# A change to a kernel

A Trainium2 kernel in raw Bass. Each change is traced through the code before it is run; then its result is given, and at the end why.

## The inputs

The reference program's inputs, by name, type and shape:

~~~text
L0_attn_x: float32 [1, 2048, 128]
L0_attn_W_disp: float32 [128, 256]
L0_attn_W_val: float32 [128, 128]
L0_attn_rel_pos_emb: float32 [64, 16]
L0_attn_W_strain: float32 [16, 16]
L0_attn_W_pos: float32 [16, 16]
L0_attn_W_bond: float32 [16, 1]
L0_attn_W_dmg: float32 [16, 16]
L0_attn_b_dmg: float32 [16]
L0_attn_W_dmg_out: float32 [16, 1]
L0_attn_b_dmg_out: float32 [1]
L0_attn_W_cproj: float32 [128, 128]
L0_ffn_m1: float32 [128, 64]
L0_ffn_m2: float32 [64, 8, 64]
L0_ffn_mb: float32 [8, 64]
L0_ffn_w1: float32 [128, 8, 64]
L0_ffn_w2: float32 [64, 8, 128]
L0_ffn_b2: float32 [128]
L1_attn_in_proj_w: float32 [512, 128]
L1_attn_out_proj_w: float32 [128, 256]
L1_attn_conv_w_f: float32 [256, 4]
L1_attn_conv_b_f: float32 [256]
L1_attn_x_proj_w_f: float32 [40, 256]
L1_attn_dt_proj_w_f: float32 [256, 8]
L1_attn_dt_proj_b_f: float32 [256]
L1_attn_A_log_f: float32 [256, 16]
L1_attn_D_f: float32 [256]
L1_attn_conv_w_r: float32 [256, 4]
L1_attn_conv_b_r: float32 [256]
L1_attn_x_proj_w_r: float32 [40, 256]
L1_attn_dt_proj_w_r: float32 [256, 8]
L1_attn_dt_proj_b_r: float32 [256]
L1_attn_A_log_r: float32 [256, 16]
L1_attn_D_r: float32 [256]
L1_ffn_Wg: float32 [128, 128]
L1_ffn_bg: float32 [128]
L1_ffn_We: float32 [8, 128, 128]
L1_ffn_be: float32 [8, 128]
L2_attn_in_proj_w: float32 [384, 128]
L2_attn_in_proj_b: float32 [384]
L2_attn_out_proj_w: float32 [128, 128]
L2_attn_out_proj_b: float32 [128]
L2_attn_Qp_w: float32 [64, 128]
L2_attn_Qp_b: float32 [64]
L2_attn_Kp_w: float32 [64, 128]
L2_attn_Kp_b: float32 [64]
L2_attn_Vp_w: float32 [128, 128]
L2_attn_Vp_b: float32 [128]
L2_attn_lam: float32 []
L2_attn_ff1_w: float32 [512, 128]
L2_attn_ff1_b: float32 [512]
L2_attn_ff2_w: float32 [128, 512]
L2_attn_ff2_b: float32 [128]
L2_attn_ln1_g: float32 [128]
L2_attn_ln1_b: float32 [128]
L2_attn_ln2_g: float32 [128]
L2_attn_ln2_b: float32 [128]
L2_ffn_w1_w: float32 [512, 128]
L2_ffn_w1_s: float32 [512]
L2_ffn_w2_w: float32 [512, 128]
L2_ffn_w2_s: float32 [512]
L2_ffn_h1_w: float32 [512, 512]
L2_ffn_h1_s: float32 [512]
L2_ffn_h2_w: float32 [512, 512]
L2_ffn_h2_s: float32 [512]
L2_ffn_w3_w: float32 [128, 512]
L2_ffn_w3_s: float32 [128]
L3_attn_w_qkv: float32 [384, 128]
L3_attn_w_o: float32 [128, 128]
L3_ffn_w_gate: int32 [384, 128]
L3_ffn_w_up: int32 [384, 128]
L3_ffn_w_down: int32 [128, 384]
~~~

## The kernel

This version passes the check below. Parts that the changes do not touch are left out, as marked.

~~~python
from contextlib import ExitStack
import concourse.bass as bass
from concourse import mybir
P = 128
T = 2048
TB = T // P
C = 128
CH = 512
NCH = T // CH
F32 = mybir.dt.float32
BF16 = mybir.dt.bfloat16
I32 = mybir.dt.int32
# ... lines 13 to 18 left out
        self.eng, self.sem, self.n, self.base = eng, sem, 0, 0
# ... lines 20 to 23 left out
    def enter(self, i, per, first=0):
# ... lines 25 to 32 left out
    def sb(self, name, shape, dt=F32):
        return self.ctx.enter_context(self.nc.sbuf_tensor(f"{self.tag}_{name}", shape, dt))
    def sem(self, name):
        return self.ctx.enter_context(self.nc.semaphore(f"{self.tag}_{name}"))
class Shared:
    pass
def setup_shared(nc, ctx, g, x_dram):
# ... lines 40 to 42 left out
    g.ident = r.sb("ident", [P, P])
# ... lines 44 to 48 left out
    g.ps = ctx.enter_context(nc.psum_tensor("ps", [P, 8 * CH], F32))
    g.x_loaded = [r.sem("x_loaded%d" % q) for q in range(NCH)]
    zeroed, ready = r.sem("ident_zeroed"), r.sem("consts_ready")
    with nc.Block() as block:
        @block.sync
        def _(sp):
            rows = x_dram.rearrange("a (b p) c -> p (a b) c", p=P)
# ... lines 56 to 73 left out
    def __init__(self, g, sem, bn=None, mv=None):
        self.bn, self.mv = g.bn if bn is None else bn, g.mv if mv is None else mv
        self.sem, self.n = sem, 0
# ... lines 77 to 86 left out
def layernorm_transpose(nc, g, tag, load=None, src=None, affine=None, natural=None, transposed=True, known=False):
    src = g.X if src is None else src
    with ExitStack() as ctx:
# ... lines 90 to 97 left out
        steps, var_ready, std_ready = r.sem("steps"), r.sem("var_ready"), r.sem("std_ready")
# ... lines 99 to 102 left out
        with nc.Block() as block:
# ... lines 104 to 141 left out
            def _(act):
# ... lines 143 to 145 left out
                for b in range(1, TB, 2):
                    act.activation(xn[:, b, :], src[:, b, :], ACT.Identity, bias=nm[:, b:b + 1], scale=rs[:, b:b + 1]).then_inc(norm_act, 1)
                for q in range(0, NCH if transposed else 0, 2):
                    act.wait_ge(tr_ready, q + 1)
                    act.copy(g.hT[:, q * CH:(q + 1) * CH], g.ps[:, q * CH:(q + 1) * CH]).then_inc(ht_ready, 1)
# ... lines 151 to 159 left out
class RowScale:
# ... lines 161 to 180 left out
    def by_act(self, act, dst, src, b):
        act.activation(dst[:, b, :], src[:, b, :], ACT.Identity, bias=self.nm[:, b:b + 1], scale=self.rs[:, b:b + 1]).then_inc(self.by_scalar, 1)
    def by_dve(self, dve, dst, src, b):
        return dve.tensor_scalar(dst[:, b, :], src[:, b, :], self.mv[:, b, 0:1], self.rs[:, b:b + 1], ALU.subtract, ALU.mult)
class LayerNorm:
    def __init__(self, nc, g, ctx, tag, load, first_bank, known=False):
        r = Room(nc, ctx, tag)
        self.g, self.load, self.at = g, load, first_bank * CH
# ... lines 189 to 193 left out
        self.steps, self.var_ready, self.std_ready, self.scale_ready = r.sem("steps"), r.sem("var_ready"), r.sem("std_ready"), r.sem("scale_ready")
# ... lines 195 to 212 left out
    def copy(self, eng, fn, q):
        eng.wait_ge(self.turned, q + 1)
        fn(self.g.hT[:, q * CH:(q + 1) * CH], self.g.ps[:, self.at + q * CH:self.at + (q + 1) * CH]).then_inc(self.copied[q % 2], 1)
    def scalar(self, act):
# ... lines 217 to 219 left out
        for b in range(1, TB, 2):
            act.activation(self.xn[:, b, :], self.g.X[:, b, :], ACT.Identity, bias=self.nm[:, b:b + 1], scale=self.rs[:, b:b + 1]).then_inc(self.norm[1], 1)
# ... lines 222 to 224 left out
    def vector(self, dve, meanwhile=None, x_loaded=None, between=None):
        step = Steps(dve, self.steps)
# ... lines 227 to 246 left out
        for b in range(0, TB, 2):
            dve.tensor_scalar(self.xn[:, b, :], self.g.X[:, b, :], self.mv[:, b, 0:1], rs[:, b:b + 1], ALU.subtract, ALU.mult).then_inc(self.norm[0], 1)
# ... lines 249 to 252 left out
def bond_attention(nc, g, I):
    NH, HS, BD, W = 16, 8, 16, 64
# ... lines 255 to 263 left out
    MOVED = 2
# ... lines 265 to 267 left out
    with ExitStack() as ctx:
        r = Room(nc, ctx, "l0a")
        A = r.sb("A", [P, 2, 2, PAD + T])
# ... lines 271 to 273 left out
        wv = r.sb("wv", [C, C])
# ... lines 275 to 284 left out
        with ExitStack() as ctx2:
# ... lines 286 to 296 left out
            def load(sp, s):
                n = 0
                def ld(dst, src):
                    nonlocal n
                    n += 1
                    sp.dma_start(dst, src, allow_slow_non_contiguous=True).then_inc(s, 16)
# ... lines 303 to 442 left out
        def window(s):
            p, q, hf, dg, k, n = place(s)
            first = A[:, hf, k, q * CH + 16 * dg + n + 1:q * CH + 16 * dg + n + 2]
            return bass.AP(first.tensor, first.offset, [list(first.ap[0]), [4, 4], [1, CH]])
        with nc.Block() as block:
# ... lines 448 to 573 left out
            def _(dve):
# ... lines 575 to 602 left out
                def subtract_max(p, b):
# ... lines 604 to 614 left out
                    dve.tensor_tensor(E[:, b, :, :], raw_l, mx[:, b, :].unsqueeze(1).broadcast_to([P, W, HH]),
                                      ALU.subtract).then_inc(emptied, 1)
# ... lines 617 to 641 left out
                def tail(w, off):
                    q, hf = divmod(w, 2)
# ... lines 644 to 667 left out
                for s in range(NT):
# ... lines 669 to 680 left out
                    for c in range(4):
                        d = 16 * dg + 4 * c + n
                        ins = dve.scalar_tensor_tensor(out[:, c, :], src[:, c, :], pos[:, d:d + 1], bank(1), ALU.add, ALU.subtract)
# ... lines 684 to 728 left out
            def _(pool):
                def a_of_t_sbuf(p):
                    q, hf = divmod(p, 2)
# ... lines 732 to 735 left out
                    pool.tensor_tensor(atb_moved[:, MOVED + p % 2 * CH:MOVED + (p % 2 + 1) * CH], at, by, ALU.subtract).then_inc(atb_moved_ready, 1)
                    pool.tensor_tensor(atb[:, p % 2, :], at, by, ALU.subtract).then_inc(atb_ready, 1)
                for s in range(NT):
# ... lines 739 to 748 left out
                    pool.tensor_tensor(out, window(s), a_of_t_for_pool(p, s).unsqueeze(1).broadcast_to([P, 4, CH]),
                                       ALU.subtract).then_inc(diff_pool, 1)
            @block.scalar
            def _(act):
# ... lines 753 to 755 left out
                def tanh(gi):
# ... lines 757 to 759 left out
                    act.activation(th[:, gi % 2, :], bank(2), ACT.Tanh, bias=hb[:, :], scale=0.5).then_inc(tanh_done, 1)
# ... lines 761 to 811 left out
def masked_ffn(nc, g, I, ahead):
# ... lines 813 to 815 left out
    with ExitStack() as ctx:
# ... lines 817 to 839 left out
        lr_ps, lr_sb, const, steps = r.sem("lr_in_psum"), r.sem("lr_copied"), r.sem("const_ready"), r.sem("steps")
# ... lines 841 to 844 left out
        with nc.Block() as block:
# ... lines 846 to 861 left out
            def _(pe):
# ... lines 863 to 874 left out
                def back(b):
# ... lines 876 to 880 left out
                    for k in range(KC):
                        mm = pe.transpose(g.ps[:, (4 + b % 2) * CH + k * P:(4 + b % 2) * CH + (k + 1) * P], mid[:, b % 2, k * P:(k + 1) * P], g.ident[:, :])
                    mm.then_inc(tr, 1)
                def last(b):
# ... lines 885 to 890 left out
                    pe.matmul(y, g.ident[:, :], g.X[:, b, :], start=True, stop=False)
# ... lines 892 to 911 left out
            def _(act):
                early_root(act, g)
                for q in range(NCH):
                    act.wait_ge(lr_ps, q + 1)
                    act.copy(lr[0:DL, q * CH:(q + 1) * CH], g.ps[0:DL, (4 + q) * CH:(5 + q) * CH]).then_inc(lr_sb, 1)
                for b in range(TB + 1):
                    if b < TB:
# ... lines 919 to 921 left out
                        act.copy(midT[:, b % 2, :], g.ps[:, (4 + b % 2) * CH:(5 + b % 2) * CH]).then_inc(mt, 1)
                    if b:
                        act.wait_ge(yps, b)
                        act.copy(g.X[:, b - 1, :], g.ps[:, (6 + (b - 1) % 2) * CH:(6 + (b - 1) % 2) * CH + C]).then_inc(xad, 1)
            @block.vector
            def _(dve):
                step = Steps(dve, steps)
# ... lines 929 to 958 left out
                    if b:
                        pick(b - 1)
                    if b >= 4:
                        statistics(b - 4)
                for b in range(TB - 3, TB):
                    statistics(b)
DI, NS, KW, R1 = 256, 16, 4, 8
HV = DI // P
DIRS = ("f", "r")
PADT = KW - 1
NB = 2 * NS
class MambaWeights:
    def __init__(self, nc, ctx, I):
        r = Room(nc, ctx, "l1w")
        self.I, self.n, self.loads = I, 0, r.sem("weights_loaded")
        self.win = r.sb("win", [C, 2 * DI])
        self.wout = r.sb("wout", [P, HV, C])
        self.cw = r.sb("cw", [P, 2, HV, KW])
# ... lines 977 to 983 stand in the diff
            self.n += 1
            sp.dma_start(dst, src, allow_slow_non_contiguous=True).then_inc(self.loads, 16)
        I = self.I
        ld(self.win[:, :], I["L1_attn_in_proj_wT"])
        ld(self.wout[:, :, :], I["L1_attn_out_proj_wT"].rearrange("(h p) c -> p h c", p=P))
        for i, d in enumerate(DIRS):
            ld(self.cw[:, i, :, :], I[f"L1_attn_conv_w_{d}"].rearrange("(h p) k -> p h k", p=P))
            ld(self.cb[:, i, :], I[f"L1_attn_conv_b_{d}"].rearrange("(h p) -> p h", p=P))
# ... lines 992 to 998 stand in the diff
def ffn_and_mamba(nc, g, I):
    with ExitStack() as ctx:
        weights = MambaWeights(nc, ctx, I)
        masked_ffn(nc, g, I, weights)
        clear_semaphores(nc)
        mamba(nc, g, weights)
def mamba(nc, g, weights):
    R = R1
    MOVED = 2
    win, wout, cw, cb, wx, wdt = weights.win, weights.wout, weights.cw, weights.cb, weights.wx, weights.wdt
    bdt, Al, Dp = weights.bdt, weights.A, weights.D
    with ExitStack() as ctx:
        r = Room(nc, ctx, "l1a")
        xc = r.sb("xc", [P, 2, HV, T])
        dt = r.sb("dt", [P, 2, HV, T])
        dtx = r.sb("dtx", [P, 2 * HV * T + 2 * MOVED])[:, MOVED:MOVED + 2 * HV * T].rearrange("p (i h t) -> p i h t", i=2, h=HV)
        U = r.sb("U", [P, HV, T])
        bcd = nc.dram_tensor("l1a_bc", [2, NB, T], F32, kind="Internal").ap()
        layernorm_transpose(nc, g, "ln2", None, known=True)
        TH = T // 2
        NBS = 3
        Bs = r.sb("Bs", [P, NBS, TH])
        b_loaded = [r.sem("b_loaded%d" % k) for k in range(NBS)]
        sz = xc[:, 0, :, :]
        with ExitStack() as ctx1:
            r1 = Room(nc, ctx1, "l1p")
# ... lines 1025 to 1036 stand in the diff
            skipd, zps, diag = r1.sem("skip_done"), r1.sem("z_in_psum"), r1.sem("skip_weights_ready")
            def v_at(i, h):
                return (h if i == 0 else 1 - h) * T
            with nc.Block() as block:
                @block.sync
# ... lines 1042 to 1054 stand in the diff
                @block.tensor
                def _(pe):
                    for h in range(HV):
                        for q in range(NCH):
# ... lines 1059 to 1140 stand in the diff
                        act.activation(e[i][:, h, :], e[i][:, h, :], ACT.Exp, scale=-1.0).then_inc(ed, 1)
# ... lines 1142 to 1166 stand in the diff
                        act.wait_ge(zps, h + 1)
                        act.wait_ge(dtd, HV)
                        act.wait_ge(skipd, HV)
                        act.activation(sz[:, h, :], g.ps[:, h * T:(h + 1) * T], ACT.Silu)
                @block.vector
                def _(dve):
                    step = Steps(dve, steps)
                    dve.memset(xi[:, :, 0:PADT], 0.0)
# ... lines 1175 to 1182 stand in the diff
                        for k in range(1, KW):
                            ins = dve.scalar_tensor_tensor(xc[:, i, h, :], xi[:, h, at[k]:at[k] + T], cw[:, i, h, k:k + 1], xc[:, i, h, :],
                                                           ALU.mult, ALU.add)
                            if k < KW - 1:
# ... lines 1187 to 1193 stand in the diff
                        dve.wait_ge(ed, n + 1)
# ... lines 1195 to 1227 stand in the diff
        NCS, NDB, NHC = 4, 5, 4
        EVERY, LAG = 2, 2
        with ExitStack() as ctx2:
            r2 = Room(nc, ctx2, "l1s")
            Cs = r2.sb("Cs", [P, NCS, TH])
            db = r2.sb("dBx", [P, NDB, TH])
            hc = r2.sb("hc", [P, NHC, TH])
            state = r2.sb("state", [P, 2, SPG])
            hs = r2.sb("h_for_pool", [P, 2 * TH + 2 * MOVED])[:, MOVED:MOVED + 2 * TH].rearrange("p (k t) -> p k t", k=2)
            c_loaded = [r2.sem("c_loaded%d" % k) for k in range(NCS)]
            dad, dbd, scd, saved = r2.sem("dA_done"), r2.sem("dBx_done"), r2.sem("scan_done"), r2.sem("state_saved")
            weighed, weighed_pool = r2.sem("weighed"), r2.sem("weighed_by_pool")
            accd, y_read = r2.sem("accumulated"), r2.sem("y_read")
            gated, yps, xad = r2.sem("gated"), r2.sem("y_in_psum"), r2.sem("x_added")
            row_stats = Statistics(g, r2.sem("row_stats"))
            def place(m):
                gr, rest = divmod(m, SPG)
                n, h = divmod(rest, HV)
                i, half = ((0, 0), (0, 1), (1, 1), (1, 0))[gr]
# ... lines 1247 to 1256 left out
            def saved_up_to(m):
                gr, rest = divmod(m, SPG)
# ... lines 1259 to 1266 left out
            with nc.Block() as block:
                @block.sync
                def _(sp):
                    for k in range(M // HV):
                        gr, i, half, n, h = place(HV * k)
                        at = slice(half * TH, (half + 1) * TH)
                        if k >= NBS:
                            sp.wait_ge(dbd, HV * (k - NBS + 1))
                            sp.dma_start(Bs[:, k % NBS, :], bcd[i, n, at].unsqueeze(0).broadcast_to([P, TH])).then_inc(b_loaded[k % NBS], 16)
                        if k >= NCS:
                            wait_weighed(sp, HV * (k - NCS + 1))
                        sp.dma_start(Cs[:, k % NCS, :], bcd[i, NS + n, at].unsqueeze(0).broadcast_to([P, TH])).then_inc(c_loaded[k % NCS], 16)
                @block.gpsimd
                def _(pool):
                    def spread(m):
# ... lines 1282 to 1286 left out
                        pool.tensor_tensor(db[:, m % NDB, :], dtx[:, i, h, half * TH:(half + 1) * TH], Bs[:, k % NBS, :],
# ... lines 1288 to 1301 left out
                def _(act):
                    for m in range(M):
# ... lines 1304 to 1308 left out
                        if m >= 2 and place(m - 2)[0] % 2 == 0:
                            act.wait_ge(scd, m - 1)
                            act.copy(*last_of(m - 2)).then_inc(saved, 1)
# ... lines 1312 to 1314 left out
                        if m == SPG + 3:
                            for k in range(HV):
                                act.wait_ge(accd, SPG - HV + k + 1)
                                act.copy(U[:, k, 0:TH], g.ps[:, (4 + 2 * k) * CH:(6 + 2 * k) * CH]).then_inc(y_read, 1)
                    early_root(act, g)
                @block.tensor
                def _(pe):
                    def seed(gr, half, h):
                        for q in range(2):
                            at = slice(half * TH + q * CH, half * TH + (q + 1) * CH)
                            y = g.ps[:, (4 + 2 * h + q) * CH:(5 + 2 * h + q) * CH]
                            if gr != 2:
                                pe.matmul(y, g.ident[:, :], U[:, h, at], start=True, stop=False)
                            if gr >= 2:
                                pe.matmul(y, win[:, h * P:(h + 1) * P], xc[:, 1, h, at], start=False, stop=False)
                    for m in range(M):
# ... lines 1331 to 1341 left out
                        for q in range(2):
                            mm = pe.matmul(g.ps[:, (4 + 2 * h + q) * CH:(5 + 2 * h + q) * CH], g.ident[:, :],
# ... lines 1344 to 1359 left out
                def _(dve):
                    def scan(m):
                        gr, i, half, n, h = place(m)
                        view = slice(None, None, -1) if i else slice(None)
                        first = 0.0 if gr % 2 == 0 else state[:, i, n * HV + h:n * HV + h + 1]
# ... lines 1365 to 1372 left out
                        dve.tensor_tensor_scan(to[:, view], hpair(m)[:, view], db[:, m % NDB, view], first,
# ... lines 1374 to 1402 left out
def gated_experts(nc, g, I, ahead):
    E = 8
    ROUND = 12582912.0
    with ExitStack() as ctx:
# ... lines 1407 to 1433 left out
        const, steps, lps, expd, hot = r.sem("const_ready"), r.sem("steps"), r.sem("logits_in_psum"), r.sem("exp_done"), r.sem("expert_known")
# ... lines 1435 to 1443 left out
        with nc.Block() as block:
# ... lines 1445 to 1464 left out
            def _(pe):
                ln.tensor(pe)
                ln.loaded(pe)
                def logits(q):
# ... lines 1469 to 1476 left out
                    mm.then_inc(lps, 1)
# ... lines 1478 to 1487 left out
                def transposes(q):
# ... lines 1489 to 1491 left out
                    for b in range(4):
                        mm = pe.transpose(g.ps[0:E, 2 * CH + b * P:2 * CH + (b + 1) * P], oh[:, 4 * q + b, :], g.ident[:, :])
                    mm.then_inc(otr, 1)
                def bias(q):
# ... lines 1496 to 1506 left out
                for q in range(NCH):
                    transposes(q)
                    experts(4 * q + 2)
                    bias(q)
# ... lines 1511 to 1516 left out
            def _(act):
                ln.scalar(act)
                def exps(q):
# ... lines 1520 to 1522 left out
                    for b in range(4 * q, 4 * q + 4):
                        act.activation(ex[:, q % 2, b % 4, :], logits_at(b), ACT.Exp, bias=nmx[:, b:b + 1], accum_out=se[:, b:b + 1]).then_inc(expd, 1)
                def onehot_copy(q):
# ... lines 1526 to 1528 left out
                    act.copy(ohT[:, q % 2, :], g.ps[0:E, 2 * CH:3 * CH]).then_inc(ocp, 1)
                def bias_copy(q):
# ... lines 1531 to 1533 left out
                    act.copy(acc[:, q % 2, :, :].rearrange("p b c -> p (b c)"), g.ps[:, 3 * CH:4 * CH]).then_inc(bcp, 1)
# ... lines 1535 to 1552 left out
            def _(dve):
                ln.vector(dve)
                step = Steps(dve, steps)
                def gate_max(q):
                    part = slice(4 * q, 4 * q + 4)
                    dve.wait_ge(lps, q + 1)
                    step(dve.tensor_reduce(mx[:, part], g.ps[:, (q % 2) * CH:(q % 2 + 1) * CH].rearrange("p (b c) -> p b c", c=C), AX, ALU.max))
                    step(dve.tensor_scalar(nmx[:, part], mx[:, part], -1.0, None, ALU.mult))
# ... lines 1561 to 1569 left out
                def gate_hot(q):
                    part = slice(4 * q, 4 * q + 4)
                    step(dve.tensor_scalar(fl[:, :], px[:, :], -0.125, C / 8 - 0.4375, ALU.mult, ALU.add))
                    step(dve.tensor_scalar(fl[:, :], fl[:, :], ROUND, None, ALU.add))
                    step(dve.tensor_scalar(fl[:, :], fl[:, :], ROUND, None, ALU.subtract))
                    step(dve.scalar_tensor_tensor(px[:, :], fl[:, :], 8.0, px[:, :], ALU.mult, ALU.add))
                    dve.tensor_tensor(oh[:, part, :], pri[:, 0:E].unsqueeze(1).broadcast_to([P, 4, E]), px[:, :].unsqueeze(2).broadcast_to([P, 4, E]),
                                      ALU.is_equal).then_inc(hot, 1)
                    dve.wait_ge(hot, q + 1)
                def probability(q):
                    part = slice(4 * q, 4 * q + 4)
                    dve.wait_ge(expd, 4 * q + 4)
                    dve.reciprocal(pr[:, part], se[:, part]).then_inc(probd, 1)
# ... lines 1583 to 1616 left out
NH, HS = 16, 8
# ... lines 1618 to 1620 left out
QC = 1024
# ... lines 1622 to 1626 left out
HB = TB // 2
def head_prepare(nc, g, ctx, tag, wqkv, bias, q_scale, k_scale, early):
# ... lines 1629 to 1640 left out
    def rows_of(sp, i, hg, dst, cols, sem):
        heads = slice(hg * 4 * HS, (hg + 1) * 4 * HS)
        for a in range(3):
            for b in range(3):
                rows = slice((3 * a + b) * HS, (3 * a + b + 1) * HS)
                sp.dma_start(dst[rows], parts[i, (a, b)[i], heads, cols].rearrange("(h e) t -> e h t", e=HS)).then_inc(sem, 16)
    def stack_q(sp, hg, qc, sem, guard=True):
# ... lines 1648 to 1654 left out
    def stack_k(sp, hg, slot, sem, cols=slice(0, T)):
# ... lines 1656 to 1672 left out
    with ExitStack() as ctx1:
        r1 = Room(nc, ctx1, tag + "p")
# ... lines 1675 to 1687 left out
        qps, qcp, steps, split = r1.sem("qk_in_psum"), r1.sem("qk_copied"), r1.sem("steps"), r1.sem("split")
        k_stored, q_stored = [r1.sem("k_stored0"), r1.sem("k_stored1")], [r1.sem("q_stored0"), r1.sem("q_stored1")]
        vps, vcp, onesd, ones_in = r1.sem("v_in_psum"), r1.sem("v_copied"), r1.sem("ones_ready"), r1.sem("ones_stacked")
        squared, selr, nps, kmd = r1.sem("squared"), r1.sem("head_rows"), r1.sem("norms_in_psum"), r1.sem("kmax_done")
        krow, krd, kcol, kcd = r1.sem("kmax_in_row"), r1.sem("kmax_row_ready"), r1.sem("kmax_in_column"), r1.sem("kmax_column_ready")
        und, umd, urow, flagged = r1.sem("guard_done"), r1.sem("guard_max_done"), r1.sem("guard_max_in_row"), r1.sem("flag_ready")
        gsplit, gstored = r1.sem("guard_split"), r1.sem("guard_stored")
        sps, mxd, tr, split2, mst = r1.sem("scores_in_psum"), r1.sem("max_done"), r1.sem("max_transposed"), r1.sem("max_split"), r1.sem("max_stored")
        gstk = r1.sem("group_stacked")
        GROUP = 16 * 9 * (NQ + 1)
        HB = TB // NQ
# ... lines 1699 to 1707 left out
        def split_guard(dve, step, done):
# ... lines 1709 to 1711 left out
            dve.tensor_tensor(mp[:, 2, :], mT[:, :], mp[:, 1, :], ALU.subtract).then_inc(done, 1)
        def store_guard(sp, done, stored):
            sp.wait_ge(done, 1)
            for c in range(NCH):
                sp.dma_start(mparts[:, :, c * CH:(c + 1) * CH].rearrange("a h t -> h a t"), mp[32 * c:32 * c + NH, :, :]).then_inc(stored, 16)
            sp.wait_ge(stored, 16 * NCH)
        with nc.Block() as block:
# ... lines 1719 to 1730 left out
            def _(pe):
# ... lines 1732 to 1744 left out
                pe.matmul(g.ps[0:1, 0:P], km[:, 0:1], g.ident[:, :], start=True, stop=True).then_inc(krow, 1)
# ... lines 1746 to 1751 left out
                mm.then_inc(vps, 1)
                pe.wait_ge(umd, 1)
                pe.matmul(g.ps[0:1, 0:P], km[:, 2:3], g.ident[:, :], start=True, stop=True).then_inc(urow, 1)
# ... lines 1755 to 1775 left out
            def _(act):
# ... lines 1777 to 1805 left out
                if bias is None:
                    act.wait_ge(vps, 1)
                    act.copy(Va[:, :, :, 0:HS].rearrange("p b h e -> p (b h) e"),
                             g.ps[:, T:2 * T].rearrange("p (b h e) -> p (b h) e", b=TB, e=HS)).then_inc(vcp, 1)
            @block.vector
            def _(dve):
                step = Steps(dve, steps)
                def parts_of(m):
# ... lines 1814 to 1816 left out
                    dve.tensor_tensor(pt[:, m, 2, :], f32[:, m, :], pt[:, m, 1, :], ALU.subtract).then_inc(split, 1)
# ... lines 1818 to 1839 left out
                if bias is None:
                    dve.wait_ge(vcp, 1)
                else:
                    dve.wait_ge(vps, 1)
                    dve.tensor_tensor(Va[:, :, :, 0:HS], g.ps[:, T:2 * T].rearrange("p (b h e) -> p b h e", b=TB, e=HS),
                                      bias[2].rearrange("p (h e) -> p h e", e=HS).unsqueeze(1).broadcast_to([P, TB, NH, HS]), ALU.add).then_inc(vcp, 1)
                    dve.wait_ge(vcp, 1)
# ... lines 1847 to 1863 left out
            def _(sp):
# ... lines 1865 to 1867 left out
                def store(m, stored):
                    i, q = which(m)
                    sp.wait_ge(split, was_split(m))
                    sp.dma_start(parts[i, :, :, q * CH:(q + 1) * CH].rearrange("a p t -> p a t"), pt[:, m, :, :]).then_inc(stored, 16)
# ... lines 1872 to 1939 left out
        mm = pe.matmul(g.ps[32 * j:32 * j + HS + 1, ACC + c * CH:ACC + (c + 1) * CH],
                       hd.Va[:, kt, hg * 4 + j, :], pT[:, (4 * n + j) % NPT, c * CH:(c + 1) * CH],
                       start=(kt == 0), stop=(kt == TB - 1))
# ... lines 1943 to 1979 left out
def head_attention(nc, g, tag, wqkv, bias, q_scale, k_scale, out_scale, wo, OT):
    with ExitStack() as ctx:
# ... lines 1982 to 1993 left out
        steps, azero, kept, back = r3.sem("steps"), r3.sem("acc_zeroed"), r3.sem("sums_stored"), [r3.sem("sums_loaded0"), r3.sem("sums_loaded1")]
# ... lines 1995 to 2013 left out
        with nc.Block() as block:
# ... lines 2015 to 2089 left out
            def _(sp):
                hd.stack_first(sp)
                hd.stack_second(sp)
                for seg in range(NSEG - 1):
# ... lines 2094 to 2103 left out
                    rows = slice(hg * 4 * HS, (hg + 1) * 4 * HS)
                    sp.dma_start(OT[rows, cols], sums[hg * 4:hg * 4 + 4, 0:HS, cols]).then_inc(back[seg % 2], 16)
                    sp.dma_start(den[rows, qc, :], sums[hg * 4:hg * 4 + 4, HS:HS + 1, cols].broadcast_to([4, HS, QC])).then_inc(back[seg % 2], 16)
            @block.scalar
            def _(act):
# ... lines 2109 to 2119 left out
                act.copy(OT[LAST_ROWS, QC:QC + CH], g.ps[LAST_ROWS, 4 * CH:5 * CH]).then_inc(last_ready[0], 1)
            @block.vector
            def _(dve):
# ... lines 2123 to 2141 left out
                def finish(seg):
                    hg, qc = divmod(seg, NQ)
                    rows, cols = slice(hg * 4 * HS, (hg + 1) * 4 * HS), slice(qc * QC, (qc + 1) * QC)
# ... lines 2145 to 2159 left out
                for c in range(2):
                    dve.wait_ge(turned, c + 1)
                    rows = g.ps[:, (2 + c) * CH:(3 + c) * CH].rearrange("p (b j e) -> p b j e", b=4, j=4)
# ... lines 2163 to 2184 left out
def find_cut(dve, step, E, kk, R, drain):
    ITERS, NB = 6, HB
    AIM = kk - 4.4
    SPREAD = 90.0
    at, lo, hi, w, d, st, mv, Z, sd, u, v, ok, cut, need, junk = R.at, R.lo, R.hi, R.w, R.d, R.st, R.mv, R.Z, R.sd, R.u, R.v, R.ok, R.cut, R.need, R.rest
# ... lines 2190 to 2261 left out
def keep_by_bisection(dve, step, E, kk, room, kept):
    ITERS = 31
    lo, hi, mid, cnt, need, up, dn, tie, rank = room
    junk = rank
    def count(at):
# ... lines 2267 to 2293 left out
class DualWeights:
    QS = 8 ** -0.5
    def __init__(self, nc, ctx, I):
        r = Room(nc, ctx, "l2w")
        R = 64
        self.I, self.n, self.R, self.loads = I, 0, R, r.sem("weights_loaded")
        self.sc = r.sb("sc", [P, 2])
        self.wo = r.sb("wo", [C, C])
        self.rows = r.sb("rows", [P, 7, C])
        self.wp = r.sb("wp", [C, 2, 2 * R])
        self.bp = r.sb("bp", [P, 2])
        self.wv = r.sb("wv", [C, C])
# ... lines 2306 to 2309 left out
        self.scaled, self.exped, self.one_more = r.sem("bias_scaled"), r.sem("exp_of_lam"), r.sem("one_more")
        self.shares, self.weighed = r.sem("shares_ready"), r.sem("bias_weighed")
    def load(self, sp):
        def ld(dst, src, slow=False):
            self.n += 1
            sp.dma_start(dst, src, allow_slow_non_contiguous=slow).then_inc(self.loads, 16)
        I, R = self.I, self.R
        ld(self.lam[:, 0:1], I["L2_attn_lam"].rearrange("(p a) -> p a", a=1).broadcast_to([P, 1]), True)
        ld(self.bqk[:, :], I["L2_attn_in_proj_b"][0:2 * C].rearrange("(i p) -> p i", p=P), True)
        for copy in range(2):
# ... lines 2320 to 2350 left out
def dual_attention(nc, g, I, weights):
    R, DFF = 64, 512
    K = DFF // P
    KEEP = max(1, int(T * 0.2))
    HSEG = NSEG // 2
    with ExitStack() as ctx:
# ... lines 2357 to 2359 left out
        sc, wo, rows, wp, bp, wv = weights.sc, weights.wo, weights.rows, weights.wp, weights.bp, weights.wv
        w, bqk, bv = weights.w, weights.bqk, weights.bv
        with ExitStack() as ctxh:
# ... lines 2363 to 2378 left out
            for half in range(2):
                blocks = range(half * HB, (half + 1) * HB)
                with ExitStack() as ctx2:
# ... lines 2382 to 2386 left out
                    qps, vps, vcp = r2.sem("qk_in_psum"), r2.sem("v_in_psum"), r2.sem("v_copied")
                    qcp, kcp = r2.sem("q_and_even_k_copied"), r2.sem("odd_k_copied")
                    sps, hmx, mxd, exd, vst = r2.sem("scores_in_psum"), r2.sem("half_max_done"), r2.sem("max_done"), r2.sem("exp_done"), r2.sem("v_stored")
                    with nc.Block() as block:
# ... lines 2391 to 2429 left out
                        def _(act):
                            def q_copy(q):
                                act.activation(qs[:, q * CH:(q + 1) * CH], g.ps[:, T + q * CH:T + (q + 1) * CH], ACT.Identity,
                                               bias=bp[:, 0:1], scale=R ** -0.5).then_inc(qcp, 1)
# ... lines 2434 to 2469 left out
                with ExitStack() as ctx34:
# ... lines 2471 to 2473 left out
                    with ExitStack() as ctx3:
                        r3 = Room(nc, ctx3, f"l2x{half}")
                        pT = r3.sb("pT", [P, NPT, QC])
                        S.at, S.lo, S.hi, S.w, S.d = [r3.sb(nm, [P, 2, HB]) for nm in ("at", "lo", "hi", "width", "move")]
# ... lines 2478 to 2480 left out
                        steps, fsteps, gsteps, kept, found = r3.sem("steps"), r3.sem("fast_steps"), r3.sem("general_steps"), r3.sem("rows_kept"), r3.sem("rest_found")
                        found_high = r3.sem("rest_found_and_port_free")
                        okd, okin, flagged = r3.sem("rows_ok"), r3.sem("ok_in_row"), r3.sem("flagged")
                        first = half * HSEG
# ... lines 2485 to 2546 left out
                    with ExitStack() as ctx4:
# ... lines 2548 to 2555 left out
                        summed, steps, fin = r4.sem("rows_summed"), r4.sem("steps"), r4.sem("sparse_done")
# ... lines 2557 to 2559 left out
                        with nc.Block() as block:
# ... lines 2561 to 2619 left out
                            def _(dve):
# ... lines 2621 to 2641 left out
                                def add_dense(q):
                                    dve.wait_ge(yps, q + 1)
                                    part = dense[:, 4 * q:4 * q + 4, :]
# ... lines 2645 to 2665 left out
        with ExitStack() as ctx4:
# ... lines 2667 to 2669 left out
            loaded, steps = r4.sem("ff_loaded"), r4.sem("steps")
# ... lines 2671 to 2678 left out
            with nc.Block() as block:
# ... lines 2680 to 2735 left out
                def _(dve):
                    step = Steps(dve, steps)
                    def copy(q):
                        dve.wait_ge(turned, q + 1)
                        dve.tensor_copy(g.hT[:, q * CH:(q + 1) * CH], g.ps[:, T + q * CH:T + (q + 1) * CH]).then_inc(ht_dve, 1)
# ... lines 2741 to 2802 left out
        sl = r.sb("silu", [P, 2, CH])
# ... lines 2804 to 2917 left out
        sl = r.sb("silu", [P, 2, CH])
# ... lines 2919 to 2976 left out
    S = T
# ... lines 2978 to 2989 left out
def store_output(nc, g, out):
    with ExitStack() as ctx:
        r = Room(nc, ctx, "out")
        stored = r.sem("stored")
# ... lines 2994 to 3005 left out
def build_program(nc, I, out, layers=LAYERS):
# ... lines 3007 to 3038 left out
    I = {k[3:]: nc.dram_tensor(k, a.shape, mybir.dt.from_np(a.dtype), kind="ExternalInput").ap() for k, a in arrays.items()}
# ... lines 3040 to 3043 left out
~~~

## The check

Each version is built for the chip and then run in the instruction-level simulator with its race detector on. The run must end, and the outputs must be finite and agree with the reference within bounds. A version can fail by a data race, a semaphore race, a deadlock, NaN or inf, wrong values, a read of memory that it has not written, or a refusal by the build. The simulator fills memory that was never written with NaN and refuses most reads of bytes that still belong to an earlier tile.

## Change 1, to the kernel above

~~~diff
--- before.py
+++ after.py
@@ -977,7 +977,7 @@
         columns = r.sb("columns", [P, 3, 2, HV])
         self.cb, self.bdt, self.D = columns[:, 0, :, :], columns[:, 1, :, :], columns[:, 2, :, :]
         self.wx = r.sb("wx", [P, 2, HV, NB + R1])
-        self.wdt = r.sb("wdt", [R1, 2, DI])
+        self.wdt = r.sb("wdt", [P, 2, DI])
         self.A = r.sb("A", [P, 2, HV, NS])
     def load(self, sp):
         def ld(dst, src):
@@ -992,7 +992,8 @@
             xw = I[f"L1_attn_x_proj_w_{d}T"].rearrange("(h p) k -> p h k", p=P)
             ld(self.wx[:, i, :, 0:NB], xw[:, :, R1:R1 + NB])
             ld(self.wx[:, i, :, NB:], xw[:, :, 0:R1])
-            ld(self.wdt[:, i, :], I[f"L1_attn_dt_proj_w_{d}T"])
+            for q in range(NCH):
+                ld(self.wdt[32 * q:32 * q + R1, i, :], I[f"L1_attn_dt_proj_w_{d}T"])
             ld(self.bdt[:, i, :], I[f"L1_attn_dt_proj_b_{d}"].rearrange("(h p) -> p h", p=P))
             ld(self.A[:, i, :, :], I[f"L1_attn_A_log_{d}"].rearrange("(h p) n -> p h n", p=P))
             ld(self.D[:, i, :], I[f"L1_attn_D_{d}"].rearrange("(h p) -> p h", p=P))
@@ -1025,12 +1026,14 @@
             xi = r1.sb("xi", [P, HV, PADT + T + PADT])
             ef = r1.sb("e", [P, HV, T])
             u = r1.sb("u", [P, HV, T])
-            wxT = r1.sb("wxT", [R, 2, HV, P])
-            wv = r1.sb("wv", [P, 2, HV, DI])
-            bc = [dt[0:NB, 1, 0, :], dt[0:NB, 1, 1, :]]
+            taps = r1.sb("taps", [P, KW, P])
+            low = dt[:, 1, 1, 0:2 * CH].rearrange("p (i t) -> p i t", i=2)
+            bc = dt[:, 1, 0, 0:2 * CH].rearrange("p (i t) -> p i t", i=2)
             e = [ef[:, :, :], xi[:, :, 0:T]]
+            SILU = {(0, 0): 1, (1, 0): 2, (0, 1): 3, (1, 1): 4}
+            CONV = ((0, 0), (0, 1), (1, 1))
             xps, xcp, convd, sil = r1.sem("x_in_psum"), r1.sem("x_copied"), r1.sem("conv_done"), r1.sem("silu_done")
-            wtr, wtc, wvp, wvc = r1.sem("wx_transposed"), r1.sem("wxT_copied"), r1.sem("wv_in_psum"), r1.sem("wv_copied")
+            tapd, convp, lps, lcp = r1.sem("taps_ready"), r1.sem("conv_in_psum"), r1.sem("low_rows_in_psum"), r1.sem("low_rows_copied")
             bcps, bccp, vps, vcp = r1.sem("bc_in_psum"), r1.sem("bc_copied"), r1.sem("v_in_psum"), r1.sem("v_copied")
             ed, ud, ld_, steps, relud, dtd = r1.sem("exp_done"), r1.sem("u_done"), r1.sem("ln_done"), r1.sem("steps"), r1.sem("relu_done"), r1.sem("dt_done")
             aready, stored = r1.sem("a_exp"), [r1.sem("bc_stored0"), r1.sem("bc_stored1")]
@@ -1042,13 +1045,16 @@
                 def _(sp):
                     for i in range(2):
                         sp.wait_ge(bccp, i + 1)
-                        sp.dma_start(bcd[i], bc[i]).then_inc(stored[i], 16)
-                        sp.wait_ge(stored[i], 16)
+                        for q in range(NCH):
+                            sp.dma_start(bcd[i, :, q * CH:(q + 1) * CH], bc[32 * q:32 * q + NB, i, :]).then_inc(stored[i], 16)
+                        sp.wait_ge(stored[i], 16 * NCH)
                         if i == 0:
                             for k in range(NBS):
                                 sp.dma_start(Bs[:, k, :], bcd[0, k, 0:TH].unsqueeze(0).broadcast_to([P, TH])).then_inc(b_loaded[k], 16)
                 @block.gpsimd
                 def _(pool):
+                    for k in range(KW):
+                        pool.tensor_tensor(taps[:, k, :], g.ident[:, :], cw[:, 1, 0, k:k + 1].broadcast_to([P, P]), ALU.mult).then_inc(tapd, 1)
                     pool.wait_ge(xps, HV)
                     for h in range(HV):
                         pool.tensor_tensor(win[:, h * P:(h + 1) * P], g.ident[:, :], Dp[:, 1, h:h + 1].broadcast_to([P, P]), ALU.mult).then_inc(diag, 1)
@@ -1059,82 +1065,86 @@
                             mm = pe.matmul(g.ps[:, h * T + q * CH:h * T + (q + 1) * CH], win[:, h * P:(h + 1) * P],
                                            g.hT[:, q * CH:(q + 1) * CH], start=True, stop=True)
                         mm.then_inc(xps, 1)
-                    pe.wait_ge(xcp, 2)
-                    for i in range(2):
-                        for k in range(HV):
-                            n = HV * i + k
-                            mm = pe.transpose(g.ps[0:R, n * P:(n + 1) * P], wx[:, i, k, NB:], g.ident[:, :])
-                    mm.then_inc(wtr, 1)
-                    pe.wait_ge(wtc, 1)
-                    for i in range(2):
-                        for k in range(HV):
-                            mm = pe.matmul(g.ps[:, (1 + i) * CH + k * DI:(1 + i) * CH + (k + 1) * DI], wxT[:, i, k, :], wdt[:, i, :],
-                                           start=True, stop=True)
-                    mm.then_inc(wvp, 1)
-                    pe.wait_ge(wvc, 1)
-                    def v_half(i, h, k):
+                    def conv_behind():
+                        pe.wait_ge(xcp, 1)
+                        pe.wait_ge(tapd, KW)
                         for q in range(NCH):
-                            mm = pe.matmul(g.ps[:, v_at(i, h) + q * CH:v_at(i, h) + (q + 1) * CH], wv[:, i, k, h * P:(h + 1) * P],
-                                           xc[:, i, k, q * CH:(q + 1) * CH], start=(k == 0), stop=(k == HV - 1))
-                        return mm
-                    def rows(i):
+                            for k in range(KW):
+                                at = 2 * PADT - k + q * CH
+                                mm = pe.matmul(g.ps[:, q * CH:(q + 1) * CH], taps[:, k, :], xi[:, 0, at:at + CH], start=(k == 0), stop=(k == KW - 1))
+                        mm.then_inc(convp, 1)
+                    def rows(i, k):
+                        for part, (first, count) in enumerate(((NB, R), (0, NB))):
+                            at = (4 * (1 - i) + part) * CH
+                            for q in range(NCH):
+                                mm = pe.matmul(g.ps[32 * q:32 * q + count, at:at + CH], wx[:, i, k, first:first + count],
+                                               xc[:, i, k, q * CH:(q + 1) * CH], start=(k == 0), stop=(k == HV - 1))
+                            if k == HV - 1:
+                                mm.then_inc((lps, bcps)[part], 1)
+                    def v_rows(i, h):
                         for q in range(NCH):
-                            for k in range(HV):
-                                mm = pe.matmul(g.ps[0:NB, i * T + q * CH:i * T + (q + 1) * CH], wx[:, i, k, 0:NB], xc[:, i, k, q * CH:(q + 1) * CH],
-                                               start=(k == 0), stop=(k == HV - 1))
-                        mm.then_inc(bcps, 1)
+                            mm = pe.matmul(g.ps[:, h * T + q * CH:h * T + (q + 1) * CH], wdt[32 * q:32 * q + R, i, h * P:(h + 1) * P],
+                                           low[32 * q:32 * q + R, i, :], start=True, stop=True)
+                        mm.then_inc(vps, 1)
                     def z_rows(h):
                         for q in range(NCH):
                             mm = pe.matmul(g.ps[:, h * T + q * CH:h * T + (q + 1) * CH], win[:, DI + h * P:DI + (h + 1) * P],
                                            g.hT[:, q * CH:(q + 1) * CH], start=True, stop=True)
                         mm.then_inc(zps, 1)
-                    for k in range(HV):
-                        pe.wait_ge(sil, k + 1)
-                        for h in range(HV):
-                            mm = v_half(0, h, k)
-                            if k == HV - 1:
-                                mm.then_inc(vps, 1)
+                    conv_behind()
+                    pe.wait_ge(xcp, 2)
+                    pe.wait_ge(sil, SILU[0, 0])
+                    rows(0, 0)
+                    pe.wait_ge(sil, SILU[0, 1])
+                    rows(0, 1)
+                    pe.wait_ge(lcp, 1)
+                    pe.wait_ge(sil, SILU[1, 0])
+                    v_rows(0, 0)
+                    pe.wait_ge(bccp, 1)
+                    v_rows(0, 1)
+                    pe.wait_ge(relud, 1)
                     pe.wait_ge(vcp, 1)
-                    rows(0)
-                    pe.wait_ge(sil, 2 * HV)
+                    pe.wait_ge(sil, SILU[1, 1])
+                    rows(1, 0)
+                    rows(1, 1)
+                    pe.wait_ge(lcp, 2)
+                    pe.wait_ge(bccp, 2)
+                    v_rows(1, 0)
+                    pe.wait_ge(relud, 2)
+                    pe.wait_ge(vcp, 2)
+                    v_rows(1, 1)
                     for h in range(HV):
-                        if h == 0:
-                            pe.wait_ge(vcp, 2)
-                        else:
-                            pe.wait_ge(bccp, 1)
-                        for k in range(HV):
-                            mm = v_half(1, h, k)
-                        mm.then_inc(vps, 1)
-                    pe.wait_ge(vcp, 3)
-                    rows(1)
-                    pe.wait_ge(vcp, 4)
-                    z_rows(0)
-                    pe.wait_ge(bccp, 2)
-                    z_rows(1)
+                        pe.wait_ge(relud, HV + h + 1)
+                        pe.wait_ge(vcp, HV + h + 1)
+                        z_rows(h)
                 @block.scalar
                 def _(act):
                     act.activation(Al[:, :, :, :], Al[:, :, :, :], ACT.Exp).then_inc(aready, 1)
                     for h in range(HV):
                         act.wait_ge(xps, h + 1)
                         act.copy(xi[:, h, PADT:PADT + T], g.ps[:, h * T:(h + 1) * T]).then_inc(xcp, 1)
-                    act.wait_ge(wtr, 1)
-                    act.copy(wxT[:, :, :, :].rearrange("r i k p -> r (i k p)"), g.ps[0:R, 0:CH]).then_inc(wtc, 1)
-                    act.wait_ge(wvp, 1)
-                    act.copy(wv[:, :, :, :].rearrange("p i k d -> p (i k d)"), g.ps[:, CH:3 * CH]).then_inc(wvc, 1)
-                    def silu(n):
-                        act.wait_ge(convd, n + 1)
-                        act.activation(xc[:, n // HV, n % HV, :], xc[:, n // HV, n % HV, :], ACT.Silu).then_inc(sil, 1)
-                    def copy_rows(i):
+                    def silu(i, h):
+                        if (i, h) == (1, 0):
+                            act.wait_ge(convp, 1)
+                            act.activation(xc[:, 1, 0, :], g.ps[:, 0:T], ACT.Silu, bias=cb[:, 1, 0:1]).then_inc(sil, 1)
+                        else:
+                            act.wait_ge(convd, CONV.index((i, h)) + 1)
+                            act.activation(xc[:, i, h, :], xc[:, i, h, :], ACT.Silu).then_inc(sil, 1)
+                    def copy_low(i):
+                        act.wait_ge(lps, i + 1)
+                        act.copy(low[:, i, :], g.ps[:, 4 * (1 - i) * CH:(4 * (1 - i) + 1) * CH]).then_inc(lcp, 1)
                         act.wait_ge(bcps, i + 1)
-                        act.copy(bc[i], g.ps[0:NB, i * T:(i + 1) * T]).then_inc(bccp, 1)
-                    def split(n):
+                        act.copy(bc[:, i, :], g.ps[:, (4 * (1 - i) + 1) * CH:(4 * (1 - i) + 2) * CH]).then_inc(bccp, 1)
+                    def absolute(n):
                         i, h = divmod(n, HV)
                         act.wait_ge(vps, n + 1)
-                        v = g.ps[:, v_at(i, h):v_at(i, h) + T]
-                        act.activation(dtx[:, i, h, :], v, ACT.Relu, bias=bdt[:, i, h:h + 1]).then_inc(relud, 1)
-                        if i:
-                            act.wait_ge(convd, 2 * HV)
-                        act.activation(e[i][:, h, :], v, ACT.Abs, bias=bdt[:, i, h:h + 1]).then_inc(vcp, 1)
+                        if n == HV:
+                            act.wait_ge(convd, len(CONV))
+                            act.wait_ge(convp, 1)
+                        act.activation(e[i][:, h, :], g.ps[:, h * T:(h + 1) * T], ACT.Abs, bias=bdt[:, i, h:h + 1]).then_inc(vcp, 1)
+                    def relu(n):
+                        i, h = divmod(n, HV)
+                        act.activation(dtx[:, i, h, :], g.ps[:, h * T:(h + 1) * T], ACT.Relu, bias=bdt[:, i, h:h + 1]).then_inc(relud, 1)
                     def exps(n):
                         i, h = divmod(n, HV)
                         act.wait_ge(vcp, n + 1)
@@ -1142,25 +1152,29 @@
                     def logs(n):
                         i, h = divmod(n, HV)
                         act.wait_ge(ud, n + 1)
-                        if i:
-                            act.wait_ge(stored[h], 16)
+                        if n == HV:
+                            for k in range(2):
+                                act.wait_ge(stored[k], 16 * NCH)
                         act.activation(dt[:, i, h, :], u[:, h, :], ACT.Ln).then_inc(ld_, 1)
-                    silu(0)
-                    silu(1)
-                    split(0)
-                    split(1)
-                    silu(2)
-                    silu(3)
+                    for i, h in sorted(SILU, key=SILU.get)[:3]:
+                        silu(i, h)
+                    copy_low(0)
+                    absolute(0)
+                    absolute(1)
+                    silu(1, 1)
                     exps(0)
                     exps(1)
-                    copy_rows(0)
+                    relu(0)
+                    relu(1)
                     logs(0)
                     logs(1)
-                    split(2)
-                    split(3)
+                    copy_low(1)
+                    absolute(2)
+                    absolute(3)
                     exps(2)
                     exps(3)
-                    copy_rows(1)
+                    relu(2)
+                    relu(3)
                     logs(2)
                     logs(3)
                     for h in range(HV):
@@ -1175,8 +1189,7 @@
                     step(dve.memset(xi[:, :, PADT + T:], 0.0))
                     dve.wait_ge(aready, 1)
                     step(dve.tensor_scalar(Al[:, :, :, :], Al[:, :, :, :], -1.0, None, ALU.mult))
-                    def conv(n):
-                        i, h = divmod(n, HV)
+                    def conv(i, h):
                         dve.wait_ge(xcp, h + 1)
                         at = [(k if i == 0 else 2 * PADT - k) for k in range(KW)]
                         step(dve.tensor_scalar(xc[:, i, h, :], xi[:, h, at[0]:at[0] + T], cw[:, i, h, 0:1], cb[:, i, h:h + 1], ALU.mult, ALU.add))
@@ -1187,7 +1200,7 @@
                                 step(ins)
                         ins.then_inc(convd, 1)
                     def skip(h):
-                        dve.wait_ge(sil, h + 1)
+                        dve.wait_ge(sil, SILU[0, h])
                         dve.tensor_scalar(U[:, h, :], xc[:, 0, h, :], Dp[:, 0, h:h + 1], None, ALU.mult).then_inc(skipd, 1)
                     def one_more(n):
                         i, h = divmod(n, HV)
@@ -1195,33 +1208,28 @@
                         if i:
                             dve.wait_ge(ld_, h + 1)
                         dve.tensor_scalar(u[:, h, :], e[i][:, h, :], 1.0, None, ALU.add).then_inc(ud, 1)
+                    def lost(n):
+                        i, h = divmod(n, HV)
+                        dve.wait_ge(ud, n + 1)
+                        step(dve.scalar_tensor_tensor(e[i][:, h, :], u[:, h, :], 1.0, e[i][:, h, :], ALU.subtract, ALU.subtract))
                     def softplus(n):
                         i, h = divmod(n, HV)
-                        dve.wait_ge(ud, n + 1)
                         dve.wait_ge(ld_, n + 1)
-                        step(dve.scalar_tensor_tensor(u[:, h, :], u[:, h, :], 1.0, e[i][:, h, :], ALU.subtract, ALU.subtract))
-                        step(dve.tensor_tensor(dt[:, i, h, :], dt[:, i, h, :], u[:, h, :], ALU.subtract))
+                        step(dve.tensor_tensor(dt[:, i, h, :], dt[:, i, h, :], e[i][:, h, :], ALU.subtract))
                         dve.wait_ge(relud, n + 1)
                         step(dve.tensor_tensor(dt[:, i, h, :], dtx[:, i, h, :], dt[:, i, h, :], ALU.add))
-                    def times_x(n):
-                        i, h = divmod(n, HV)
                         dve.tensor_tensor(dtx[:, i, h, :], dt[:, i, h, :], xc[:, i, h, :], ALU.mult).then_inc(dtd, 1)
-                    for n in range(2 * HV):
-                        conv(n)
+                    for i, h in CONV:
+                        conv(i, h)
                     for h in range(HV):
                         skip(h)
-                    one_more(0)
-                    one_more(1)
-                    softplus(0)
-                    times_x(0)
-                    softplus(1)
-                    one_more(2)
-                    one_more(3)
-                    times_x(1)
-                    softplus(2)
-                    times_x(2)
-                    softplus(3)
-                    times_x(3)
+                    for i in range(2):
+                        for n in range(HV * i, HV * (i + 1)):
+                            one_more(n)
+                        for n in range(HV * i, HV * (i + 1)):
+                            lost(n)
+                        for n in range(HV * i, HV * (i + 1)):
+                            softplus(n)
         NG = 4
         SPG = NS * HV
         M = NG * SPG
~~~

### Trace

1. Hunks in diff order.
   - `wdt` grows from `[R1, 2, DI]` to `[P, 2, DI]`, with the same 2048 bytes per partition.
   - The load of `wdt` becomes four DMAs per direction, to partitions 0, 32, 64 and 96, 8 rows each.
   - `wxT` and `wv` go, and `taps` comes. `low` views `dt[:, 1, 1, 0:1024]` and `bc` views `dt[:, 1, 0, 0:1024]`. `SILU` and `CONV` appear. `tapd`, `convp`, `lps`, `lcp` replace `wtr`, `wtc`, `wvp`, `wvc`.
   - SP stores `bc` with four DMAs per direction. Pool builds `taps`.
   - PE gains `conv_behind` (banks 0 to 3), `rows` (two banks per direction) and `v_rows` (K = 8). Its waits are rewritten.
   - ACT takes the silu of (1, 0) from PSUM, copies low rows, and splits Abs from Relu.
   - DVE runs three convolutions, and `lost` is split out of `softplus`.

2. Space and loads. `wxT` took 2·2·128·4 = 2048 bytes and `wv` took 4096 bytes. `taps` takes 4·128·4 = 2048 bytes, so the room shrinks. Each `ld` raises `self.n`, so a count taken from it follows the six extra loads. The lines that wait on it are left out.

3. Pool. `taps[:, k, :]` is `g.ident[:, :]` times `cw[:, 1, 0, k:k + 1].broadcast_to([P, P])`: SBUF operands only, [128, 128] each. It has the form of the `win` products and is legal for GpSimd. Each adds 1 to `tapd`, and PE waits for `KW` = 4.

4. PE, `conv_behind`. It waits `pe.wait_ge(xcp, 1)` and `pe.wait_ge(tapd, KW)`. Banks 0 to 3 held x of h = 0, which ACT has copied out once `xcp` is 1, so the PSUM overwrite is ordered.
   The moving operand is `xi[:, 0, at:at + CH]` with `at = 2 * PADT - k + q * CH`.
   - q = 0, k = 0: columns 6 to 517. q = 0, k = 3: columns 3 to 514. The head padding 0 to 2 is never read.
   - q = 2, k = 1: columns 1029 to 1540, interior.
   - q = 3, k = 0: at = 1542, columns 1542 to 2053. k = 1: up to 2052. k = 2: up to 2051. k = 3: up to 2050.
   The row has PADT + T + PADT = 2054 columns, so nothing is out of bounds.

5. Who writes columns 2051 to 2053? ACT's copy is `act.copy(xi[:, h, PADT:PADT + T], ...)`, that is columns 3 to 2050. The tail comes only from `step(dve.memset(xi[:, :, PADT + T:], 0.0))` on DVE, in this same block.
   Does any wait carry that memset to PE? `xcp` is raised by ACT, whose preceding work is the Exp of `Al` and `act.wait_ge(xps, h + 1)`; `xps` comes from PE itself. `tapd` is raised by Pool, and no wait on DVE stands before the taps. The memset's `step` uses `steps`, which DVE's own helper takes; PE waits on nothing from DVE here. The first `sil` wait on PE, which would bring in `convd` and so DVE, comes after `conv_behind()`.
   So three matmuls (q = 3, k = 0, 1, 2) read bytes that DVE writes, with no path between them. The Trainium skill's overview says engines run in parallel and synchronize only through semaphores. In the old code only DVE's `conv` read the padding, behind its own `step`.

6. Could timing hide it? DVE's memsets are tiny and start at once, while PE first runs eight matmuls of 512 columns and then waits for an ACT copy. The values would most likely be zero by then. The detector, however, needs an ordering, not a likely time, so the outcome is a race rather than NaN.

7. PE, `rows`. Direction 0 uses banks 4 and 5, direction 1 banks 0 and 1. Each q writes quadrant q (8 or 32 columns), with start at k = 0 and stop at k = 1. The Trainium skill's PSUM page says `first_mm` clears per bank and quadrant, so four open groups in one bank do not disturb each other. Column tiles may share a bank on disjoint partitions. Banks 4 and 5 were freed by `xcp` 2. Banks 0 and 1 are freed by `relud` 1 and `vcp` 1.

8. ACT, `copy_low` reads all 128 partitions, but only 8 per quadrant are new in the low bank. The other rows hold finite values of the x matmuls (bank 4) or of `v_rows(0, 0)` (bank 0), whose completion ACT has already waited for. `v_rows` uses only `low[32 * q:32 * q + R, i, :]`, so stale rows are inert.

9. PE, `v_rows`. Row tile q pairs `wdt[32 * q:32 * q + R]` with `low` at the same partitions and writes bank 4h + q, so distinct row tiles use distinct banks. (0, 0) overwrites the `conv_behind` banks after `sil` 2. (0, 1) overwrites banks 4 and 5 after `bccp` 1. (1, 0) follows `lcp` 2 and `bccp` 2. (1, 1) follows `relud` 2 and `vcp` 2. `z_rows` follows `relud` and `vcp` at 3 and 4.

10. Progress. ACT's order gives `sil` = 1, 2, 3 for (0,0), (1,0), (0,1), matching `SILU`. `silu(1, 1)` needs `convd` 3, which DVE reaches without PE's later work. `relu(0)` needs no log, so PE's `relud` 1 is met. `copy_low(1)` comes after logs 0 and 1, which need `ud` 1 and 2. No cycle appears.

11. Reuse of `dt`. `logs(2)` waits `stored[k]` at 64 for both k, so the DMAs have read `bc`. `logs(3)` overwrites `low` after `ud` 4, hence after `vps` 4 and both `v_rows(1, ·)`. Abs into `xi` for n = 2 waits `convd` 3 and `convp` 1, so the convolutions have finished reading. `lost` reads `u` after `ud`, and its `step` ends before `one_more(2)` rewrites it.

12. Weighing. Steps 7 to 11 close. Step 5 does not: the tail padding of `xi` is written by DVE and read by PE without an order, on every schedule. The forecast is a data race on SBUF between that memset and the last-chunk matmuls of `conv_behind`.

Verdict before the run: it fails with a data race (chance of passing: 6 in 100).

### Result

The version failed with a data race.

~~~text
RaceCondition: Single-core race (core 0)
READ(l1p_xi) without proper synchronization with prior op WRITE(l1p_xi) which is DVE instruction #987, but this READ is only synchronized with DVE instructions through #985.
Prior Instruction I-6467 : DVE Memset out=[dt.float32@l1p_xi_set+2051:[[4108, 128], [2054, 2], [1, 3]]] mode=Const constant=0  update:S[l1p_steps]++1
Current Instruction I-6324 :  PE Matmult out=[dt.float32@ps_set+1536:[[4096, 128], [1, 512]]] in=[dt.float32@l1p_xi_set+1542:[[4108, 128], [1, 512]], dt.float32@l1p_taps_set:[[512, 128], [1, 128]]] start_tensor_calc=True stop_tensor_calc=False tile_size=(128, 128) tile_position=(0, 0) 
~~~

## Trying a fix

Step 5 found this: the message's PE matmul reads `l1p_xi_set+1542`, 512 columns, so 1542 to 2053, while DVE memset #987 writes from column 2051. PE knows DVE only through #985. A repair must give `conv_behind` that memset's completion; its own `l1p_steps` increment already marks it.

~~~diff
--- before.py
+++ after.py
@@ -1069,4 +1069,5 @@
                         pe.wait_ge(xcp, 1)
                         pe.wait_ge(tapd, KW)
+                        pe.wait_ge(steps, 1)
                         for q in range(NCH):
                             for k in range(KW):
~~~

The tail memset is the first instruction passed to `step`, and the message shows it adding 1 to `l1p_steps`, so a wait for 1 orders it before every tap matmul. Later increments are likely safe: the left-out helper should wait for each count before DVE goes on. DVE needs nothing from PE before that memset, so no cycle arises. The remaining risk is a second fault in the quadrant-packed rows or the reuse of `dt`. Chance of passing: 87 in 100.

The patched version passed the check.

The run confirms that the one wait closes the race, and nothing further showed; the patched version was not run on a chip. The patch cures the fault and keeps the whole change. It also orders the tap matmuls that read no tail column after the memset, which the fault does not require. That later `steps` increments are safe was said as likely, resting on the left-out helper; the run raised no objection. No other printed PE line reads `xi`.

## Why change 1 failed

A read on one engine needs a semaphore path from every engine that wrote the bytes. The Trainium skill's overview gives the reason: each engine has its own instruction stream. Before the change only DVE's `conv` read this padding, after the stepped memset.

A chip has the same missing edge. The short memset would likely finish first there, since PE runs eight matmuls beforehand; this was not run.

The trace in hindsight. The forecast was right, by the right cause. Step 5 decided it, by asking for each of PE's waits which engine raises it. The column ranges of step 4 hold on a recount, and step 6 rightly said that the detector needs an order and not a likely time.

Step 2 left the weight-load waits open because their lines are left out. The patched version keeps the loads, the PSUM reuse and the `dt` views of steps 2 and 7 to 11, and the check raised no objection to them.

To carry over. When a change moves a computation to another engine, list every writer of the operand's full column range, padding included, and find a wait on the new reader that carries each one. A wait for the main body's copy does not by itself cover padding that a third engine fills.
